# A change to a kernel

A Trainium2 kernel in Tile. Each change is traced through the code before it is run; then its result is given, and at the end why.

## The inputs

From the reference program:

~~~python
kernel_name = 'mk_gnn_preln_d1_gnn_r8_ca77dd'
_drawn_inputs = setup_inputs
def setup_inputs(seed: int=0):
    np.random.seed(seed)
    _w = jnp.asarray
    def _rec_inputs():
        import jax
        import jax.numpy as jnp
        _gk = jax.random.key(seed)
        x = -0.000202 + 1 * jax.random.normal(jax.random.fold_in(_gk, 1), (6250, 128), jnp.float32)
        src = jax.random.randint(jax.random.fold_in(_gk, 2), (200000,), 0, 6250, jnp.int32)
        dst = jnp.minimum((6250 * jax.random.uniform(jax.random.fold_in(_gk, 3), (200000,)) ** 2.0).astype(jnp.int32), 49999)
        _o = jnp.argsort(dst, stable=True)
        src = src[_o]
        dst = dst[_o]
        edge_attr_20 = jax.random.uniform(jax.random.fold_in(_gk, 11), (200000, 20), jnp.float32, 0.0, 1)
        edge_weight1 = jax.random.uniform(jax.random.fold_in(_gk, 13), (200000, 1), jnp.float32, 0.0, 1)
        return (x, src, dst, edge_attr_20, edge_weight1)
    x, src, dst, edge_attr_20, edge_weight1 = _rec_inputs()
    def _L0_gnn_setup():
        import jax, jax.numpy as jnp
        import numpy as np
        N_ATOMS = 6250
        N_PAIRS = 200000
        F = 128
        NF = 128
        RBF = 20
        LOG2 = float(np.log(2.0))
        def shifted_softplus(x):
            return jax.nn.softplus(x) - LOG2
        key = jax.random.key(seed)
        ks = jax.random.split(key, 12)
        inv = lambda n: 1.0 / np.sqrt(n)
        return {'atomic_embedding': jax.random.normal(ks[0], (N_ATOMS, F), jnp.float32), 'pair_indices': jax.random.randint(ks[1], (2, N_PAIRS), 0, N_ATOMS, jnp.int32), 'f_ij': jax.random.uniform(ks[2], (N_PAIRS, RBF), jnp.float32), 'f_ij_cutoff': jax.random.uniform(ks[3], (N_PAIRS, 1), jnp.float32), 'W_in': jax.random.normal(ks[4], (F, NF), jnp.float32) * inv(F), 'W_f1': jax.random.normal(ks[5], (RBF, NF), jnp.float32) * inv(RBF), 'b_f1': jnp.zeros((NF,), jnp.float32), 'W_f2': jax.random.normal(ks[6], (NF, NF), jnp.float32) * inv(NF), 'b_f2': jnp.zeros((NF,), jnp.float32), 'W_o1': jax.random.normal(ks[7], (NF, F), jnp.float32) * inv(NF), 'b_o1': jnp.zeros((F,), jnp.float32), 'W_o2': jax.random.normal(ks[8], (F, F), jnp.float32) * inv(F), 'b_o2': jnp.zeros((F,), jnp.float32)}
    _L0_gnn_all = _L0_gnn_setup()
    _L0_gnn_in = {k: v for k, v in _L0_gnn_all.items() if k in ('W_in', 'W_f1', 'b_f1', 'W_f2', 'b_f2', 'W_o1', 'b_o1', 'W_o2', 'b_o2')}
    del _L0_gnn_all
    return {'x': x, 'src': src, 'dst': dst, 'edge_attr_20': edge_attr_20, 'edge_weight1': edge_weight1, 'L0_gnn_W_in': _L0_gnn_in['W_in'], 'L0_gnn_W_f1': _L0_gnn_in['W_f1'], 'L0_gnn_b_f1': _L0_gnn_in['b_f1'], 'L0_gnn_W_f2': _L0_gnn_in['W_f2'], 'L0_gnn_b_f2': _L0_gnn_in['b_f2'], 'L0_gnn_W_o1': _L0_gnn_in['W_o1'], 'L0_gnn_b_o1': _L0_gnn_in['b_o1'], 'L0_gnn_W_o2': _L0_gnn_in['W_o2'], 'L0_gnn_b_o2': _L0_gnn_in['b_o2']}
def setup_inputs(seed=0):
    import zlib
    import numpy as np
    out = dict(_drawn_inputs(seed))
    spreads = {'L0_gnn_b_f1': (0.0, 0.1),
     'L0_gnn_b_f2': (0.0, 0.1),
     'L0_gnn_b_o1': (0.0, 0.1),
     'L0_gnn_b_o2': (0.0, 0.1)}
    factors = {}
    for name, (base, spread) in spreads.items():
        noise = np.random.default_rng([zlib.crc32(name.encode()), seed]).standard_normal(out[name].shape)
        drawn = base * np.exp(spread * noise) if base else spread * noise
        out[name] = jnp.asarray(drawn.astype(out[name].dtype))
    for name, factor in factors.items():
        out[name] = (out[name] * factor).astype(out[name].dtype)
    return out
~~~

## The kernel

This version passes the check below. Parts that the changes do not touch are left out, as marked.

~~~python
from contextlib import ExitStack
import concourse.bass as bass
import concourse.tile as tile
from concourse import mybir
from concourse._compat import with_exitstack
F32 = mybir.dt.float32
BF16 = mybir.dt.bfloat16
I32 = mybir.dt.int32
I16 = mybir.dt.int16
F16 = mybir.dt.float16
AF = mybir.ActivationFunctionType
ALU = mybir.AluOpType
AX = mybir.AxisListType
PSUM = bass.MemoryType.PSUM
# ... lines 15 to 17 left out
P = 128
SC = 1024
SEG = 512
# ... lines 21 to 23 left out
SLOTS = GRP * CAP + OVC
MP0 = 14
MPS = 3
RND = 4
RKQ = 8
PW = 388
# ... lines 30 to 36 left out
def tile_gnn(ctx: ExitStack, tc: tile.TileContext, x, fB, cT, srcT, srcr, dstr, win_, wf1, wf2, bias, bo1c, wo1,
# ... lines 38 to 45 left out
    FE = RB * BE // P
    NSC = EP // SC
    HALF = NSC // 2
    spread = big(NSC)
    NCH = -(-n_edges // P)
    NQ = -(-NCH // 4)
    NPT = NP // P
    groups = node_groups(NP)
    tgroups = [(g * 512, min(4, (NP - g * 512) // P)) for g in range(-(-NP // 512))]
    NG = len(groups)
    caps = base_caps(NP, NSC)
    ACC_R = NP + P
    ZR = 10 if ACC_R % 10 == 0 else 1
    K1_END, K2_END, K3_END = 2, 8, 140
    Z2, Z3 = [0,0,1,1,2,2,3,3,4,4], [5+2*j for j in range(10)]
    CE = min(128, EP // P)
    GN = NP // GRP
# ... lines 63 to 74 stand in the diff
    dp = ctx.enter_context(tc.tile_pool(name="dp", bufs=1, space=DRAM))
# ... lines 76 to 82 stand in the diff
        a_ = dp.tile([ACC_R, P], F32, name=f"acc{k}")
        accs.append(a_)
    tab = dp.tile([NP * 3, P], BF16, name="tab")
    reld = dp.tile([NSC, SC], BF16, name="reld")
    src16 = dp.tile([NSC, SC], I16, name="src16")
    fsd = dp.tile([NB, 6, RB * BE], BF16, name="fsd")
    dropd = dp.tile([P, EP // P], BF16, name="dropd")
    con = cp.tile([P, 16], F32, name="con")
    loads = {}
    st = {}
    fst = {}
    idt = cp.tile([P, P], F32, name="idt")
    x_sb = cp.tile([P, NPT, P], F32, name="x_sb")
    win_sb = cp.tile([P, P], F32, name="win_sb")
    w1f = wk.tile([K1, P], F32, tag="a", name="w1f")
    w2 = cp.tile([P, P], F32, name="w2")
    bf = cp.tile([3, P], F32, name="bf")
    bo2b = cp.tile([P, P], F32, name="bo2b")
# ... lines 101 to 134 left out
    def prep_stat(g):
# ... lines 136 to 143 left out
        nc.vector.tensor_scalar(var[:, :T], mv[:, :T, 1], EPS, None, op0=ALU.add)
        pst[g] = {"mv": mv, "var": var}
    def prep_rs0(g):
        T = groups[g][1]
        r0 = wk.tile([P, 4], F32, tag="r0", name="r0", bufs=1)
        nc.scalar.activation(r0[:, :T], pst[g]["var"][:, :T], AF.Ln)
        nc.scalar.activation(r0[:, :T], r0[:, :T], AF.Exp, scale=-0.5)
        pst[g]["r0"] = r0
    def prep_norm(g):
        o, T = groups[g]
        rs = wk.tile([P, 4], F32, tag="rs", name="rs", bufs=1)
        r0 = pst[g]["r0"]
        nc.vector.tensor_tensor(rs[:, :T], r0[:, :T], r0[:, :T], op=ALU.mult)
        nc.vector.tensor_tensor(rs[:, :T], rs[:, :T], pst[g]["var"][:, :T], op=ALU.mult)
        nc.vector.tensor_scalar(rs[:, :T], rs[:, :T], -0.5, 1.5, op0=ALU.mult, op1=ALU.add)
        nc.vector.tensor_tensor(rs[:, :T], rs[:, :T], r0[:, :T], op=ALU.mult)
        xn = wk.tile([P, 4, P], F32, tag="rm", name="xn", bufs=1)
        for t in range(T):
            nc.vector.tensor_scalar(xn[:, t], x_sb[:, o // P + t], pst[g]["mv"][:, t, 0:1], rs[:, t:t + 1],
                                    op0=ALU.subtract, op1=ALU.mult)
# ... lines 164 to 170 stand in the diff
    def prep_relu(g):
        T = groups[g][1]
        h = wk.tile([P, 4, P], F32, tag="h", name="h", bufs=1)
        nc.scalar.activation(h[:, :T], pst[g]["hps"][:, :T], AF.Relu)
# ... lines 175 to 181 stand in the diff
    def prep_x1(g):
        T = groups[g][1]
        x3 = wk.tile([P, 4, 3, P], BF16, tag="x3", name="x3", bufs=1)
        nc.scalar.copy(x3[:, :T, 0], pst[g]["xs"][:, :T])
        pst[g]["x3"] = x3
    def prep_rm(g):
        T = groups[g][1]
        rm = wk.tile([P, 4, P], F32, tag="rm", name="rm", bufs=1)
        nc.vector.tensor_tensor(rm[:, :T], pst[g]["xs"][:, :T], pst[g]["x3"][:, :T, 0], op=ALU.subtract)
        pst[g]["rm"] = rm
    def prep_x2(g):
        T = groups[g][1]
        nc.scalar.copy(pst[g]["x3"][:, :T, 1], pst[g]["rm"][:, :T])
    def prep_x3(g):
        o, T = groups[g]
        w = T * P
        x3 = pst[g]["x3"]
# ... lines 199 to 227 left out
    def load_sc(s):
        n = min(SC, NQ * SEG - s * SC)
        pp, hh, nh = s % HALF, s // HALF, n // SEG
        top = caps[s]
        ft = fts[s % len(fts)]
        b, o = s * SC // BE, s * SC % BE
        nc.sync.dma_start(ft[:KF, :n], fsd[b].rearrange("g (r e) -> (g r) e", r=RB)[:, o:o + n])
        sb = ld.tile([P, SC], I16, tag="sb", name="sb")
        nc.sync.dma_start(sb[:, :n], src16[s:s + 1, :n].to_broadcast([P, n]))
        rb = ld.tile([NR, SC], BF16, tag="rb", name="rb")
        nc.sync.dma_start(rb[:, :n], reld[s:s + 1, :n].to_broadcast([NR, n]))
        wn = ld.tile([NR, 2, P], BF16, tag="wn", name="wn")
        _, regs = nc.values_load_multi_w_load_instructions(
            base_i[pp:pp + 1, hh, 0:nh], engines=[SP], min_val=0, max_val=top,
            skip_runtime_bounds_check_because="clamped on the chip to [0, top]")
        for j in range(nh):
            nc.sync.dma_start(wn[:, j, :], tab[bass.ds(regs[j] * 3, NR), :])
        loads[s] = (ft, sb, rb, wn)
# ... lines 246 to 254 stand in the diff
        nc.scalar.activation(e, e, AF.Exp, scale=-1.0)
        st[q]["e"] = e
    def s1_ln(q):
        l = wk.tile([P, 512], F32, tag="l", name="l")
        nc.scalar.activation(l, st[q]["e"], AF.Ln, bias=half, scale=0.5)
        st[q]["l"] = l
    def s1_oh(q):
        rb = loads[q // 2][2]
        j = q % 2
        oh = wk.tile([NR, 512], BF16, tag="oh", name="oh")
        nc.vector.tensor_scalar(oh, rb[:, j * SEG:(j + 1) * SEG], rowid[:NR], None, op0=ALU.is_equal)
        st[q]["oh"] = oh
    def s1_eq(q):
        if q in mpi:
# ... lines 269 to 275 stand in the diff
    def s1_guard(q):
        a = wk.tile([P, 512], F32, tag="a", name="a")
        nc.vector.scalar_tensor_tensor(a, st[q]["z"], 0.0, st[q]["l"], op0=ALU.max, op1=ALU.add)
        st[q]["a"] = a
    def nchunks(q):
        return min(4, NCH - 4 * q)
# ... lines 282 to 293 stand in the diff
            nc.tensor.matmul(W[:, c, :], st[q]["a"][:, c * P:(c + 1) * P], w2, start=False, stop=(c == 3))
        st[q]["W"] = W
    def s2_copy(q):
        xc = wk.tile([P, 4, P], F32, tag="xc", name="xc")
        for c in range(4):
            nc.scalar.mul(xc[:, c, :], st[q]["xg"][:, c, :], cT_sb[:, 4 * q + c:4 * q + c + 1])
        st[q]["xc"] = xc
    def s2_m(q):
        m = ms[q % 3]
        nc.vector.tensor_tensor(m[:, :, :P], st[q]["W"], st[q]["xc"], op=ALU.mult)
        st[q]["m"] = m
    def s3_pe(q):
        if q in mpi:
            return
# ... lines 308 to 329 stand in the diff
        if late.get("jg") != q // 8:
            late["jg"] = q // 8
            late["jd"] = sp_.tile([P, 32], F32, tag="jd", name="jd", bufs=2)
            q8 = q // 8 * 32
            n8 = min(32, EP // P - q8)
            nc.vector.tensor_scalar(late["jd"][:, :n8], srcT_sb[:, q8:q8 + n8], trash, None, op0=ALU.subtract)
        jd = late["jd"][:, 4 * (q % 8):4 * (q % 8) + 4]
        ji = sp_.tile([P, 4], I32, tag="ji", name="ji")
        nc.vector.scalar_tensor_tensor(jf, s[:, :, 128], wgt2, jd, op0=ALU.is_lt, op1=ALU.mult)
        nc.vector.tensor_scalar(ji, jf, trash, None, op0=ALU.add)
        st[q]["ji"] = ji
    def acc_of(k):
        if k < K1_END:
            return 0
        if k < K2_END:
            return k % 2
# ... lines 346 to 351 left out
    def scatter(s, ji):
        k = acc_of(sc_n[0])
        sc_n[0] += 1
        nc.gpsimd.indirect_dma_start(out=accs[k][:, :], out_offset=bass.IndirectOffsetOnAxis(ap=ji, axis=0), in_=s,
                                     in_offset=None, compute_op=ALU.add)
    rk = {}
    mp = {}
    def rank_group(r):
        q0 = mpq[RKQ * r]
        w = 4 * MPS
# ... lines 362 to 367 left out
        G = wk.tile([P, 4 * RKQ, GRP], BF16, tag="G", name="G", bufs=1)
        nc.vector.tensor_tensor(G, ge[:, :, :GRP], ge[:, :, 1:], op=ALU.subtract)
        cnt = wk.tile([P, 4 * RKQ], F32, tag="cnt", name="cnt", bufs=1)
        nc.vector.tensor_reduce(cnt, ge[:, :, 1:GRP], axis=AX.X, op=ALU.add)
        loc = wk.tile([P, 4 * RKQ], F32, tag="loc", name="loc", bufs=1)
        nc.vector.scalar_tensor_tensor(loc, cnt, float(-GN), srcf, op0=ALU.mult, op1=ALU.add)
        ext = wk.tile([P, 4 * RKQ, 3], BF16, tag="ext", name="ext")
        nc.vector.tensor_copy(ext[:, :, 0], loc)
        nc.vector.tensor_tensor(ext[:, :, 1], loc, ext[:, :, 0], op=ALU.subtract)
        nc.vector.tensor_copy(ext[:, :, 2], cnt)
        rk[r] = {"G": G, "cnt": cnt, "ext": ext}
    def before_me(ps_t, src, w):
        n = src.shape[1]
        nc.tensor.matmul(ps_t, tri, src, start=True, stop=False)
        o = ps_t.rearrange("p (j c) -> p j c", c=4 * w)
        v = src.rearrange("p (j c) -> p j c", c=4 * w)
# ... lines 384 to 390 stand in the diff
        pr = wk.tile([P, 4 * RKQ, GRP], F32, tag="pr", name="pr", bufs=1)
        nc.vector.tensor_tensor(pr, rk[r]["ps"][:, :4 * RKQ * GRP].rearrange("p (x g) -> p x g", g=GRP), rk[r]["G"],
                                op=ALU.mult)
        rank = wk.tile([P, 4 * RKQ], F32, tag="rank", name="rank", bufs=1)
        nc.vector.tensor_reduce(rank, pr, axis=AX.X, op=ALU.add)
        ov = wk.tile([P, 4 * RKQ], BF16, tag="ov", name="ov", bufs=1)
# ... lines 397 to 403 stand in the diff
        q0 = mpq[RKQ * r]
        w = 4 * MPS
        po = rk[r]["po"][:, :4 * RKQ]
        ov = rk[r]["ov"]
        a = wk.tile([P, 4 * RKQ], F32, tag="ra", name="ra", bufs=1)
        nc.vector.scalar_tensor_tensor(a, rk[r]["cnt"], float(CAP), rk[r]["rank"], op0=ALU.mult, op1=ALU.add)
        t = wk.tile([P, 4 * RKQ], F32, tag="rt", name="rt", bufs=1)
        nc.vector.scalar_tensor_tensor(t, po, float(GRP * CAP), a, op0=ALU.add, op1=ALU.subtract)
        nc.vector.tensor_tensor(t, t, ov, op=ALU.mult)
        nc.vector.tensor_tensor(a, a, t, op=ALU.add)
        nc.vector.scalar_tensor_tensor(t, po, float(OVC), ov, op0=ALU.is_ge, op1=ALU.mult)
        pos = wk.tile([P, 4 * RKQ], F32, tag="pos", name="pos")
        nc.vector.scalar_tensor_tensor(pos, t, 4096.0, a, op0=ALU.mult, op1=ALU.add)
        d = dropT[:, 4 * q0:4 * q0 + w * RKQ].rearrange("p (j c) -> p j c", c=w)[:, :, :4]
        nc.vector.tensor_copy(d, t.rearrange("p (j c) -> p j c", c=4))
        rk[r] = {"pos": pos, "ext": rk[r]["ext"]}
    def perm_oh(q):
        r, j = divmod(mpi[q], RKQ)
        pm = wk.tile([P, 4, SLOTS], BF16, tag="pm", name="pm")
# ... lines 423 to 432 stand in the diff
        pt = mp[q]["pt"]
        if k == 1:
            rem = wk.tile([P, 4, P], F32, tag="rem", name="rem", bufs=1)
            nc.vector.tensor_tensor(rem, st[q]["m"][:, :, :P], pt[:, :, :P], op=ALU.subtract)
            mp[q]["rem"] = rem
            r, j = divmod(mpi[q], RKQ)
            nc.vector.tensor_copy(pt[:, :, 3 * P:3 * P + 3], rk[r]["ext"][:, 4 * j:4 * j + 4])
        else:
# ... lines 441 to 447 stand in the diff
        mp[q]["q", s] = t
    def perm_out(q, s):
        if s == 0:
            mp[q]["ms"] = wk.tile([P, 4, PW], BF16, tag="ms", name="mst", bufs=2 * RND)
        nc.scalar.copy(mp[q]["ms"][:, s, :3 * P + 3], mp[q].pop(("q", s))[:, :3 * P + 3])
    def perm_loc(q):
        lo = wk.tile([P, 4], F32, tag="lo", name="lo", bufs=2 * RND)
        nc.vector.tensor_tensor(lo, mp[q]["ms"][:, :, 3 * P], mp[q]["ms"][:, :, 3 * P + 1], op=ALU.add)
# ... lines 456 to 462 stand in the diff
            pt = mp[q]["pt"][:, c]
            nc.tensor.matmul(o[:, :P + 3], w, pt[:, 2 * P:3 * P + 3], start=(c == 0), stop=False)
            nc.tensor.matmul(o[:, :P], w, pt[:, P:2 * P], start=False, stop=False)
            nc.tensor.matmul(o[:, :P], w, pt[:, :P], start=False, stop=(c == 3))
        mp[q]["po"] = t
    def over_out(q):
        h = mpi[q] % 2 * OVC
        mo = mos[mpi[q] // 2 % 2]
        nc.scalar.copy(mo[h:h + OVC, :P + 3], mp[q].pop("po")[h:h + OVC, :P + 3])
    def over_idx(q):
        mo = mos[mpi[q] // 2 % 2]
        so = sp_.tile([P, 2], F32, tag="ovs", name="ovs", bufs=2)
        nc.vector.scalar_tensor_tensor(so[:, 0:1], mo[:, P + 2:P + 3], float(GN), mo[:, P:P + 1], op0=ALU.mult,
                                       op1=ALU.add)
        nc.vector.tensor_tensor(so[:, 1:2], so[:, 0:1], mo[:, P + 1:P + 2], op=ALU.add)
        dg = wk.tile([P, P], F32, tag="dg", name="dg", bufs=1)
# ... lines 479 to 485 stand in the diff
        eq = wk.tile([P, P], F32, tag="oeq", name="oeq", bufs=1)
# ... lines 487 to 493 stand in the diff
        s = sp_.tile([P, 132], F32, tag="os", name="os", bufs=2)
        nc.scalar.copy(s, mp[q].pop("sum")[:, :132])
        mp[q]["os"] = s
    def over_ji(q):
        s, so = mp[q]["os"], mp[q]["so"]
        jd = sp_.tile([P, 2], F32, tag="ojd", name="ojd", bufs=2)
        nc.vector.tensor_scalar(jd[:, 0:1], so[:, 1:2], trash, None, op0=ALU.subtract)
        nc.vector.scalar_tensor_tensor(jd[:, 1:2], s[:, 131:132], wgt2, jd[:, 0:1], op0=ALU.is_lt, op1=ALU.mult)
        ji = sp_.tile([P, 1], I32, tag="oji", name="oji", bufs=2)
        nc.vector.tensor_scalar(ji, jd[:, 1:2], trash, None, op0=ALU.add)
        mp[q]["ji"] = ji
    def over_scatter(q):
        scatter(mp[q]["os"][:, :P], mp[q]["ji"][:, 0:1])
    def unit_oh(r, s):
        for q in mpq[r * RND:(r + 1) * RND]:
            so = wk.tile([P, GN], BF16, tag="so", name="so", bufs=RND + 1)
            nc.vector.tensor_scalar(so, iot, mp[q]["lo"][:, s:s + 1], None, op0=ALU.is_equal)
            mp[q]["oh"] = so
    un = {}
# ... lines 513 to 519 stand in the diff
            for k in range(3):
                for g in range(2):
                    v = slice(g * CAP, (g + 1) * CAP)
                    nc.tensor.matmul(ts[g][:, :HN], mp[q]["ms"][v, s, k * P:(k + 1) * P],
                                     mp[q]["oh"][v, h * HN:(h + 1) * HN], start=(q == qs[0] and k == 0),
                                     stop=(q == qs[-1] and k == 2))
        un[r, s, h] = ts
    def unit_evac(r, s, h):
        for g, t in enumerate(un.pop((r, s, h))):
            o = (2 * s + g) * GN + h * HN
            v = accT[:, o:o + HN]
            if r == 0:
                nc.vector.tensor_copy(v, t[:, :HN])
            else:
                nc.vector.tensor_tensor(v, t[:, :HN], v, op=ALU.add)
    def s3_scatter(q):
        if q in mpi:
            return
        for c in range(nchunks(q)):
            scatter(st[q]["s"][:, c, :P], st[q]["ji"][:, c:c + 1])
        del st[q]
    idx = {}
    late = {}
    def load_idx(s):
        dst_sb = wk.tile([HALF, SC], I32, tag="pm", name="dst_sb")
        nc.sync.dma_start(dst_sb, dstr[s * HALF:(s + 1) * HALF])
        src_i = wk.tile([HALF, SC], I32, tag="pm", name="src_i")
        nc.sync.dma_start(src_i, srcr[s * HALF:(s + 1) * HALF])
        idx[s] = (dst_sb, src_i)
    def src_cols(a, b):
        t_ = wk.tile([P, b - a], I32, tag="pt", name="srci")
        nc.sync.dma_start(t_, srcT[:, a:b])
        nc.gpsimd.tensor_copy(srcT_sb[:, a:b], t_)
    def src_cast(s, eng):
        s16 = wk.tile([HALF, SC], I16, tag="pt", name="s16")
        eng.tensor_copy(s16, idx[s][1])
        nc.sync.dma_start(src16[s * HALF:(s + 1) * HALF, :], s16)
    with tc.manual_schedule():
# ... lines 558 to 590 left out
        def split3(dst, src, rows, c0, tag):
# ... lines 592 to 598 left out
            for k in range(1, 3):
                nc.vector.scalar_tensor_tensor(dst, p[:, k], con[:rows, c0 + k:c0 + k + 1], dst, op0=ALU.mult,
                                               op1=ALU.add)
        def rel(s):
# ... lines 603 to 609 left out
            rel_b = wk.tile([HALF, SC], BF16, tag="pt", name="rel_b")
# ... lines 611 to 622 left out
        prep_relu(0)
# ... lines 624 to 627 left out
        prep_x1(0)
# ... lines 629 to 649 left out
        if NQ > 2:
# ... lines 651 to 656 left out
        def at(i, point, fn, *a):
            hooks.setdefault((i, point), []).append((fn, a))
        def run(i, point):
            for fn, a in hooks.pop((i, point), []):
                fn(*a)
# ... lines 662 to 666 left out
        if spread:
            at(3, "D2", rel_ext, 0, rel0)
# ... lines 669 to 676 left out
        if spread:
            at(12, "L", load_idx, 1)
            at(14, "D2", second_half)
        else:
            load_idx(1)
            second_half()
        for j in range(ZR):
            at(Z2[j] if spread else 0, "L", zero_piece, nc.sync, 2, j)
        for j in range(ZR):
            at(Z3[j] if spread else 0, "L", zero_piece, nc.sync, 3, j)
        for g in range(1, NG):
            if not spread:
                xt_load(g)
                for fn in (prep_stat, prep_rs0, prep_norm, prep_tp, prep_relu, prep_mm, prep_x1, prep_rm, prep_x2,
                           prep_x3):
                    fn(g)
                continue
            t0 = prep_start(g)
            at(t0 - 3, "L", xt_load, g)
            at(t0 - 1, "D2", prep_stat, g)
# ... lines 697 to 705 stand in the diff
        for b in range(1, NB):
            t0 = 2 if b == 1 else 8 * b - 8
            if b > 1:
                at(max(0, t0 - 3), "L", fb_load, b)
            at(t0, "A1", fb_1, b)
# ... lines 711 to 717 stand in the diff
            nc.sync.dma_start(wo1_sb, wo1)
            nc.sync.dma_start(wo2_sb, wo2)
        def late_bias():
# ... lines 721 to 729 stand in the diff
            nc.sync.dma_start(t_[:, :T], accs[0][o:o + T * P, :].rearrange("(t p) f -> p t f", p=P))
# ... lines 731 to 737 stand in the diff
        def r0_add(g):
            o, T = tgroups[g]
            v = accT[:, o:o + T * P]
            u = pst["p", g].rearrange("p t f -> p (t f)")[:, :T * P]
            nc.vector.tensor_tensor(v, u, v, op=ALU.add)
        def x_bias(t):
            n = min(4, NPT - t)
            v = x_sb[:, t:t + n]
# ... lines 746 to 755 stand in the diff
            at(min(i + 2, NQ + 3), "PE2", r0_tp, g)
            at(min(i + 3, NQ + 4), "D1", r0_add, g)
# ... lines 758 to 810 stand in the diff
            if 0 <= i - 1 < NQ:
                s2_m(i - 1)
            if 0 <= i - 2 < NQ:
                s3_pe(i - 2)
                s3_copy(i - 2, 0)
# ... lines 816 to 826 stand in the diff
    dmax = cp.tile([P, 1], F32, name="dmax")
    nc.vector.tensor_reduce(dmax, dropT, axis=AX.X, op=ALU.max)
# ... lines 829 to 835 stand in the diff
    nc.vector.tensor_reduce(flag1, fps[:, 0:5], axis=AX.X, op=ALU.max)
    flagi = cp.tile([1, 1], I32, name="flagi")
    nc.vector.tensor_scalar(flagi, flag1, 0.0, float(NCH), op0=ALU.is_gt, op1=ALU.mult)
    trips = nc.values_load(flagi, min_val=0, max_val=NCH, skip_runtime_bounds_check_because="0 or the number of chunks")
    with tc.For_i(0, trips, 1) as ci:
        dcol = wk.tile([P, 1], I32, bufs=1, tag="dcol", name="dcol")
        nc.sync.dma_start(dcol, dstr.rearrange("s (e o) -> (s e) o", o=1)[bass.ds(ci * P, P), :])
        rcol = wk.tile([P, 1], BF16, bufs=1, tag="rcol", name="rcol")
        nc.sync.dma_start(rcol, reld.rearrange("s (e o) -> (s e) o", o=1)[bass.ds(ci * P, P), :])
        scol = wk.tile([P, 1], I32, bufs=1, tag="scol", name="scol")
        nc.sync.dma_start(scol, srcr.rearrange("s (e o) -> (s e) o", o=1)[bass.ds(ci * P, P), :])
        ccol = wk.tile([P, 1], F32, bufs=1, tag="ccol", name="ccol")
        nc.sync.dma_start(ccol, cT[:, bass.ds(ci, 1)])
        xcol = wk.tile([P, 1], BF16, bufs=1, tag="xcol", name="xcol")
        nc.sync.dma_start(xcol, dropd[:, bass.ds(ci, 1)])
        sb = wk.tile([P, P], I32, bufs=1, tag="rem", name="fsb")
        nc.sync.dma_start(sb, srcr.rearrange("s e -> (s e)")[bass.ds(ci * P, P)].unsqueeze(0).to_broadcast([P, P]))
        ft = wk.tile([P, P], BF16, tag="oh", name="fft")
        nc.vector.memset(ft[96:P, :], 1.0)
        fsel = fsd.rearrange("b g (r e) -> b (g r) e", r=RB)
        nc.sync.dma_start(ft[:KF, :], fsel[bass.ds(ci // (BE // P), 1), :, bass.ds((ci % (BE // P)) * P, P)]
                          .rearrange("o m e -> (o m) e"))
        x3 = wk.tile([P, 3, P], BF16, tag="pt", name="fx3")
        nc.gpsimd.indirect_dma_start(out=x3.rearrange("p k f -> p (k f)"), out_offset=None,
                                     in_=tab.rearrange("(n k) f -> n (k f)", k=3),
                                     in_offset=bass.IndirectOffsetOnAxis(ap=dcol[:, 0:1], axis=0))
        ok = wk.tile([P, 4], F32, bufs=1, tag="ok", name="ok")
        nc.vector.tensor_scalar(ok[:, 0:1], rcol, float(WIN), None, op0=ALU.is_ge)
        nc.vector.tensor_scalar(ok[:, 1:2], rcol, 0.0, None, op0=ALU.is_lt)
        nc.vector.tensor_tensor(ok[:, 2:3], ok[:, 0:1], ok[:, 1:2], op=ALU.add)
        nc.vector.scalar_tensor_tensor(ok[:, 3:4], ok[:, 2:3], xcol, ccol, op0=ALU.max, op1=ALU.mult)
# ... lines 867 to 873 stand in the diff
        nc.scalar.activation(e, e, AF.Exp, scale=-1.0)
# ... lines 875 to 889 stand in the diff
        dlt = wk.tile([P, 2], F32, bufs=1, tag="dlt", name="dlt")
        nc.vector.tensor_scalar(dlt[:, 0:1], scol, trash, None, op0=ALU.subtract)
        nc.vector.scalar_tensor_tensor(dlt[:, 1:2], pp[:, 128:129], wgt2, dlt[:, 0:1], op0=ALU.is_lt, op1=ALU.mult)
        ji = wk.tile([P, 1], I32, bufs=1, tag="fji", name="fji")
        nc.vector.tensor_scalar(ji, dlt[:, 1:2], trash, None, op0=ALU.add)
        nc.gpsimd.indirect_dma_start(out=accs[1][:, :], out_offset=bass.IndirectOffsetOnAxis(ap=ji[:, 0:1], axis=0),
                                     in_=s, in_offset=None, compute_op=ALU.add)
    edge.close()
    la = ctx.enter_context(tc.tile_pool(name="la", bufs=TAIL_AHEAD + 2))
    tk = ctx.enter_context(tc.tile_pool(name="tk", bufs=3))
    pt = ctx.enter_context(tc.tile_pool(name="pt", bufs=2, space=PSUM))
    with tc.manual_schedule():
        tl = {}
        TG = len(tgroups)
        def t_load(g, k):
            o, T = tgroups[g]
            t_ = la.tile([P, 4, P], F32, tag=f"a{k}", name="ta_in")
            nc.sync.dma_start(t_[:, :T], accs[k][o:o + T * P, :].rearrange("(t p) f -> p t f", p=P))
            tl.setdefault(g, {})[k] = t_
        def t_sum1(g):
            T = tgroups[g][1]
            a2 = tl[g][2]
            nc.gpsimd.tensor_tensor(a2[:, :T], a2[:, :T], tl[g][3][:, :T], op=ALU.add)
        def t_sum2(g):
# ... lines 914 to 916 left out
            eng.tensor_tensor(a1[:, :T], a1[:, :T], tl[g][2][:, :T], op=ALU.add)
        def t_tp(g):
            tp = pt.tile([P, 4, P], F32, tag="tp", name="tp")
            for t in range(tgroups[g][1]):
                nc.tensor.transpose(tp[:, t, :], tl[g][1][:, t, :], idt)
            tl[g]["tp"] = tp
        def t_cp(g):
            o, w = tgroups[g][0], tgroups[g][1] * P
            oT = tk.tile([P, 512], F32, tag="oT", name="oT")
            nc.vector.tensor_tensor(oT[:, :w], tl[g]["tp"].rearrange("p t f -> p (t f)")[:, :w], accT[:, o:o + w],
                                    op=ALU.add)
            tl[g]["oT"] = oT
        def t_z(g):
            w = tgroups[g][1] * P
            z = pt.tile([P, 512], F32, tag="z", name="tz", bufs=4)
# ... lines 932 to 942 left out
        def t_act(g):
            w = tgroups[g][1] * P
            a = tk.tile([P, 512], F32, tag="a", name="ta")
            nc.vector.scalar_tensor_tensor(a[:, :w], tl[g]["z"][:, :w], nbo1, tl[g]["l"][:, :w], op0=ALU.max,
                                           op1=ALU.add)
            tl[g]["act"] = a
        def t_y(g):
            y = pt.tile([P, 4, P], F32, tag="y", name="ty")
# ... lines 951 to 953 left out
        def t_out(g):
# ... lines 955 to 957 left out
            nc.vector.tensor_tensor(y[:, :T], tl[g]["y"][:, :T], x_sb[:, o // P:o // P + T, :], op=ALU.add)
# ... lines 959 to 968 left out
        for j in range(-1, TG + 4):
            if TAIL_AHEAD <= j + TAIL_AHEAD < TG:
                for k in (1, 2, 3):
                    t_load(j + TAIL_AHEAD, k)
            if j + 1 < TG:
                t_sum1(j + 1)
                t_sum2(j + 1)
            if 0 <= j < TG:
                t_tp(j)
            if 0 <= j - 1 < TG:
                t_cp(j - 1)
                t_z(j - 1)
            if 0 <= j - 3 < TG:
                t_act(j - 3)
                t_y(j - 3)
            if 0 <= j - 1 < TG:
                t_ln(j - 1)
# ... lines 986 to 992 stand in the diff
    return [(0, first // P)] + [(o, min(2, (n - o) // P)) for o in range(first, n, 256)]
def big(n_sc):
    return n_sc >= 64
def prep_start(g):
    return 6 + PREP_GAP * (g - 1)
def base_caps(n, n_sc):
    groups = node_groups(n)
    caps = []
    for s in range(n_sc):
        ready = n
        if big(n_sc) or s < 2:
            for g in range(1, len(groups)):
                if prep_start(g) + 3 >= 2 * s - 4:
                    ready = groups[g][0]
                    break
        caps.append(ready - WIN)
    return caps
def _layout(inputs):
# ... lines 1011 to 1017 left out
    be = 4 * SC
# ... lines 1019 to 1024 left out
    dstp = np.pad(dst, (0, pad), mode="edge")
# ... lines 1026 to 1077 left out
~~~

## The check

Each version is built for the chip and then run in the instruction-level simulator with its race detector on. The run must end, and the outputs must be finite and agree with the reference within bounds. A version can fail by a data race, a semaphore race, a deadlock, NaN or inf, wrong values, a read of memory that it has not written, or a refusal by the build. The simulator fills memory that was never written with NaN and refuses most reads of bytes that still belong to an earlier tile. Tile gives a tile its slot at its first write; tiles of one tag take their slots in the order in which the code first writes them, while other ready work may be reordered; a deadlock over slots is found when the kernel is built. The race detector takes semaphore waits and drains, with what follows from them, as order. Queue order serves between TensorE's matmuls and transposes, except in the row-tile case below; on another engine it does not order a compute instruction's write after an earlier compute instruction's read, whatever the distance. It also counts as data races, when nothing orders them, two engines on one PSUM bank and 32-partition quadrant, reads included; two matmuls from different row tiles of one tiling mode into one bank and quadrant; and two Pool instructions in which different Q7 cores both read or both write the same 16 partitions, the cores being counted from each operand's start partition. A wait on an engine's compute instruction covers its earlier compute instructions. Most reads of SBUF or PSUM bytes last written under another tensor's name are refused, padding included.

## Change 1, to the kernel above

~~~diff
--- before.py
+++ after.py
@@ -63,12 +63,12 @@
     HN = GN // 2
     mpq = sorted_quads(NQ)
     mpi = {q: n for n, q in enumerate(mpq)}
-    scat = [0] * (NQ + 8)
+    scat = [0] * (NQ + 12)
     for q in range(NQ):
         if q not in mpi:
-            scat[q + 2] += min(4, NCH - 4 * q)
+            scat[q + 3] += min(4, NCH - 4 * q)
     for q in mpq[1::2]:
-        scat[q + 6] += 1
+        scat[q + 9] += 1
     RET = max(120, sum(scat) - 64)
     ret_at = min(i for i in range(len(scat)) if sum(scat[:i + 1]) >= RET)
     cp = ctx.enter_context(tc.tile_pool(name="cp", bufs=1))
@@ -76,7 +76,7 @@
     edge = ctx.enter_context(ExitStack())
     ld = edge.enter_context(tc.tile_pool(name="ld", bufs=3))
     wk = edge.enter_context(tc.tile_pool(name="wk", bufs=2))
-    sp_ = edge.enter_context(tc.tile_pool(name="sp", bufs=4))
+    sp_ = edge.enter_context(tc.tile_pool(name="sp", bufs=5))
     ps = edge.enter_context(tc.tile_pool(name="ps", bufs=2, space=PSUM))
     accs = []
     for k in range(NACC):
@@ -164,7 +164,7 @@
         pst[g]["xn"] = xn
     def prep_tp(g):
         T = groups[g][1]
-        hps = ps.tile([P, 4, P], F32, tag="P", name="hps")
+        hps = ps.tile([P, 4, P], F32, tag="B", name="hps", bufs=4)
         for t in range(T):
             nc.tensor.transpose(hps[:, t, :], pst[g]["xn"][:, t, :], idt)
         pst[g]["hps"] = hps
@@ -175,7 +175,7 @@
         pst[g]["h"] = h
     def prep_mm(g):
         T = groups[g][1]
-        xps = ps.tile([P, 4, P], F32, tag="P", name="xps")
+        xps = ps.tile([P, 4, P], F32, tag="B", name="xps", bufs=4)
         for t in range(T):
             nc.tensor.matmul(xps[:, t, :], pst[g]["h"][:, t, :], win_sb, start=True, stop=True)
         pst[g]["xs"] = xps
@@ -246,9 +246,9 @@
     def s1_pe(q):
         ft = loads[q // 2][0]
         j = q % 2
-        z = ps.tile([P, 512], F32, tag="z", name="z", bufs=1)
+        z = ps.tile([P, 512], F32, tag="A", name="z", bufs=4)
         nc.tensor.matmul(z, ws, ft[:K1, j * SEG:(j + 1) * SEG], start=True, stop=True)
-        st[q] = {"z": z}
+        st.setdefault(q, {})["z"] = z
     def s1_exp(q):
         e = wk.tile([P, 512], F32, tag="e", name="e")
         nc.scalar.activation(e, st[q]["z"], AF.Abs)
@@ -269,7 +269,7 @@
             return
         sb = loads[q // 2][1]
         j = q % 2
-        eq = wk.tile([P, 4, P], F32, tag="eq", name="eq", bufs=3)
+        eq = wk.tile([P, 4, P], F32, tag="eq", name="eq")
         nc.vector.tensor_tensor(eq, sb[:, j * SEG:(j + 1) * SEG].rearrange("p (c i) -> p c i", c=4),
                                 srcT_sb[:, q * 4:q * 4 + 4].unsqueeze(2).to_broadcast([P, 4, P]), op=ALU.is_equal)
         st[q]["eq"] = eq
@@ -282,12 +282,12 @@
     def s2_pe_x(q):
         wn = loads[q // 2][3]
         j = q % 2
-        xg = ps.tile([P, 4, P], F32, tag="xg", name="xg", bufs=1)
+        xg = ps.tile([P, 4, P], F32, tag="A", name="xg", bufs=4)
         for c in range(4):
             nc.tensor.matmul(xg[:, c, :], st[q]["oh"][:, c * P:(c + 1) * P], wn[:, j, :], start=True, stop=True)
         st[q]["xg"] = xg
     def s2_pe_w(q):
-        W = ps.tile([P, 4, P], F32, tag="W", name="W", bufs=1)
+        W = ps.tile([P, 4, P], F32, tag="A", name="W", bufs=4)
         nc.tensor.matmul(W.rearrange("p c f -> p (c f)"), ones3[:, :P], b2rep.rearrange("k c f -> k (c f)"),
                          start=True, stop=False)
         for c in range(4):
@@ -308,22 +308,19 @@
         m = st[q]["m"]
         st[q]["p"] = []
         for h in range(2):
-            pp = ps.tile([P, 2, 256], F32, tag="P", name="pp")
+            pp = ps.tile([P, 2, 256], F32, tag="B", name="pp", bufs=4)
             for c in range(2):
                 k = 2 * h + c
                 nc.tensor.matmul(pp[:, c, :129], st[q]["eq"][:, k, :], m[:, k, :129], start=True, stop=True)
             st[q]["p"].append(pp)
     def s3_copy(q, h):
         if q in mpi:
-            if h == 0:
-                part_cast(q, 0)
             return
         if h == 0:
             st[q]["s"] = sp_.tile([P, 4, 132], F32, tag="s", name="s")
         nc.scalar.copy(st[q]["s"][:, 2 * h:2 * h + 2, :129], st[q]["p"][h][:, :, :129])
     def s3_idx(q):
         if q in mpi:
-            part_rem(q, 1)
             return
         s = st[q]["s"]
         jf = sp_.tile([P, 4], F32, tag="jf", name="jf")
@@ -384,7 +381,7 @@
         for k in range(1, 4):
             nc.tensor.matmul(o[:, :, k * w:], onesb, v[:, :, :(4 - k) * w], start=False, stop=(k == 3))
     def rank_count(r):
-        t = ps.tile([P, 512], F32, tag="dn", name="rkp", bufs=3)
+        t = ps.tile([P, 512], F32, tag="B", name="rkp", bufs=4)
         before_me(t[:, :4 * RKQ * GRP], rk[r]["G"].rearrange("p x g -> p (x g)"), GRP)
         rk[r]["ps"] = t
     def rank_own(r):
@@ -397,7 +394,7 @@
         nc.vector.tensor_scalar(ov, rank, float(CAP), None, op0=ALU.is_ge)
         rk[r]["rank"], rk[r]["ov"] = rank, ov
     def rank_over(r):
-        t = ps.tile([P, 512], F32, tag="dn", name="rko", bufs=3)
+        t = ps.tile([P, 512], F32, tag="B", name="rko", bufs=4)
         before_me(t[:, :4 * RKQ], rk[r]["ov"], 1)
         rk[r]["po"] = t
     def rank_slot(r):
@@ -423,10 +420,10 @@
         for c in range(4):
             nc.vector.tensor_scalar(pm[:, c], iot[:, :SLOTS], rk[r]["pos"][:, 4 * j + c:4 * j + c + 1], None,
                                     op0=ALU.is_equal)
-        mp[q] = {"pm": pm}
+        mp.setdefault(q, {})["pm"] = pm
     def part_cast(q, k):
         if k == 0:
-            mp[q]["pt"] = wk.tile([P, 4, PW], BF16, tag="pt", name="pt")
+            mp.setdefault(q, {})["pt"] = wk.tile([P, 4, PW], BF16, tag="pt", name="pt")
         src_ = st[q]["m"][:, :, :P] if k == 0 else mp[q]["rem"]
         nc.scalar.copy(mp[q]["pt"][:, :, k * P:(k + 1) * P], src_)
     def part_rem(q, k):
@@ -441,7 +438,7 @@
             nc.vector.tensor_tensor(pt[:, :, 2 * P:3 * P], mp[q]["rem"], pt[:, :, P:2 * P], op=ALU.subtract)
             del st[q]
     def permute(q, s):
-        t = ps.tile([P, 512], F32, tag="dn", name="pq", bufs=3)
+        t = ps.tile([P, 512], F32, tag="B", name="pq", bufs=4)
         for c in range(4):
             nc.tensor.matmul(t[:, :3 * P + 3], mp[q]["pm"][:, c, s * P:(s + 1) * P], mp[q]["pt"][:, c, :3 * P + 3],
                              start=(c == 0), stop=(c == 3))
@@ -456,7 +453,7 @@
         mp[q]["lo"] = lo
     def over_pe(q):
         h = mpi[q] % 2 * OVC
-        t = ps.tile([P, 512], F32, tag="dn", name="po", bufs=3)
+        t = ps.tile([P, 512], F32, tag="B", name="po", bufs=4)
         o = t[h:h + OVC]
         for c in range(4):
             w = mp[q]["pm"][:, c, GRP * CAP:]
@@ -479,7 +476,7 @@
         nc.vector.tensor_scalar(dg, idt, so[:, 1:2], None, op0=ALU.mult)
         mp[q]["so"], mp[q]["dg"] = so, dg
     def over_row(q):
-        t = ps.tile([P, 512], F32, tag="dn", name="orow", bufs=3)
+        t = ps.tile([P, 512], F32, tag="B", name="orow", bufs=4)
         nc.tensor.matmul(t[:, :P], onesf, mp[q]["dg"], start=True, stop=True)
         mp[q]["row"] = t
     def over_eq(q):
@@ -487,7 +484,7 @@
         nc.vector.tensor_scalar(eq, mp[q].pop("row")[:, :P], mp[q]["so"][:, 1:2], None, op0=ALU.is_equal)
         mp[q]["eq"] = eq
     def over_sum(q):
-        t = ps.tile([P, 512], F32, tag="dn", name="osum", bufs=3)
+        t = ps.tile([P, 512], F32, tag="B", name="osum", bufs=4)
         nc.tensor.matmul(t[:, :132], mp[q]["eq"], mos[mpi[q] // 2 % 2][:, :132], start=True, stop=True)
         mp[q]["sum"] = t
     def over_copy(q):
@@ -513,7 +510,7 @@
     def unit_pe(r, s, h):
         ts = []
         for g in range(2):
-            t = ps.tile([P, 512], F32, tag="dn", name="un", bufs=3)
+            t = ps.tile([P, 512], F32, tag="B", name="un", bufs=4)
             ts.append(t)
         qs = mpq[r * RND:(r + 1) * RND]
         for q in qs:
@@ -697,9 +694,9 @@
             at(t0, "A1", prep_rs0, g)
             at(t0, "D2", prep_norm, g)
             at(t0 + 1, "PE2", prep_tp, g)
-            at(t0 + 2, "A1", prep_relu, g)
+            at(t0 + 2, "A0", prep_relu, g)
             at(t0 + 2, "PE2", prep_mm, g)
-            at(t0 + 3, "A1", prep_x1, g)
+            at(t0 + 3, "A0", prep_x1, g)
             at(t0 + 3, "D1", prep_rm, g)
             at(t0 + 3, "A2", prep_x2, g)
             at(t0 + 3, "D2", prep_x3, g)
@@ -711,7 +708,7 @@
             at(t0, "D2", fb_2, b)
             at(t0 + 1, "A1", fb_3, b)
             at(t0 + 1, "D2", fb_4, b)
-        mid = NQ // 2 if spread else 0
+        mid = NQ // 6 * 3 if spread else 0
         def late_loads():
             nc.sync.dma_start(bo2b, bias[1:2, :].to_broadcast([P, P]))
             nc.sync.dma_start(bo1_sb, bo1c)
@@ -721,9 +718,11 @@
             nc.vector.tensor_scalar(nbo1, bo1_sb, -1.0, None, op0=ALU.mult)
             bb = wk.tile([P, 4, P], F32, tag="rm", name="bb", bufs=1)
             nc.vector.tensor_copy(bb[:, 0], bo1_sb.to_broadcast([P, P]))
-            bps = ps.tile([P, 4, P], F32, tag="P", name="bps")
+            bps = ps.tile([P, 4, P], F32, tag="B", name="bps", bufs=4)
             nc.tensor.matmul(bps[:, 0], bb[:, 0], wo2_sb, start=True, stop=True)
-            nc.vector.tensor_tensor(bo2b, bo2b, bps[:, 0], op=ALU.add)
+            late["bps"] = bps
+        def late_add():
+            nc.vector.tensor_tensor(bo2b, bo2b, late["bps"][:, 0], op=ALU.add)
         def r0_load(g):
             o, T = tgroups[g]
             t_ = wk.tile([P, 4, P], F32, tag="pm", name="r0t")
@@ -731,7 +730,7 @@
             pst["r", g] = t_
         def r0_tp(g):
             T = tgroups[g][1]
-            tp = ps.tile([P, 4, P], F32, tag="dn", name="rtp", bufs=3)
+            tp = ps.tile([P, 4, P], F32, tag="B", name="rtp", bufs=4)
             for t in range(T):
                 nc.tensor.transpose(tp[:, t, :], pst["r", g][:, t, :], idt)
             pst["p", g] = tp
@@ -746,10 +745,11 @@
             nc.vector.tensor_tensor(v, v, bo2b.unsqueeze(1).to_broadcast([P, n, P]),
                                     op=ALU.add)
         at(mid, "L", late_loads)
-        at(mid + 2 if spread else 0, "D2", late_bias)
+        at(mid + 6 if spread else 0, "PE2", late_bias)
+        at(mid + 7 if spread else 0, "D1", late_add)
         for t in range(0, NPT, 4):
             i = mid + 8 * (t // 4) if spread else 0
-            at(min(i + 4, NQ + 1), "D2", x_bias, t)
+            at(min(i + 9, NQ + 1), "D2", x_bias, t)
         for g in range(len(tgroups)):
             i = ret_at + 3 + g
             at(min(i, NQ + 2), "L", r0_load, g)
@@ -758,53 +758,63 @@
         for r in range(len(mpq) // RKQ):
             i = mpq[RKQ * r]
             at(i - 4, "D2", rank_group, r)
-            at(i - 3, "PE2", rank_count, r)
-            at(i - 3, "D2", rank_own, r)
-            at(i - 2, "PE2", rank_over, r)
-            at(i - 2, "D2", rank_slot, r)
+            at(i - 2, "PE2", rank_count, r)
+            at(i - 1, "D1", rank_own, r)
+            at(i, "PE2", rank_over, r)
+            at(i + 1, "D1", rank_slot, r)
         for q in mpq:
-            at(q + 1, "D2", perm_oh, q)
+            at(q + 2, "A2", part_cast, q, 0)
+            at(q + 2, "D2", part_rem, q, 1)
+            at(q + 2, "D2", perm_oh, q)
             at(q + 3, "A1", part_cast, q, 1)
-            at(q + 3, "D1", part_rem, q, 2)
+            at(q + 3, "D2", part_rem, q, 2)
             for s in range(4):
-                at(q + 3 + s // 2, "PE2", permute, q, s)
-                at(q + 3 + s // 2, "A2", perm_out, q, s)
+                at(q + 4 + s // 2, "PE2", permute, q, s)
+                at(q + 5 + s // 2, "A0", perm_out, q, s)
             at(q + 4, "PE2", over_pe, q)
-            at(q + 4, "A2", over_out, q)
-            at(q + 4, "D2", perm_loc, q)
+            at(q + 5, "A0", over_out, q)
+            at(q + 6, "D1", perm_loc, q)
             if mpi[q] % 2:
-                at(q + 5, "D1", over_idx, q)
-                at(q + 5, "PE2", over_row, q)
-                at(q + 5, "D2", over_eq, q)
-                at(q + 6, "PE2", over_sum, q)
-                at(q + 6, "A2", over_copy, q)
-                at(q + 6, "D2", over_ji, q)
-                at(q + 6, "S", over_scatter, q)
+                at(q + 5, "D2", over_idx, q)
+                at(q + 6, "PE2", over_row, q)
+                at(q + 7, "D1", over_eq, q)
+                at(q + 8, "PE2", over_sum, q)
+                at(q + 9, "A0", over_copy, q)
+                at(q + 9, "D1", over_ji, q)
+                at(q + 9, "S", over_scatter, q)
         for r in range(len(mpq) // RND):
             i = mpq[RND * r + RND - 1]
             for u in range(8):
                 s, h = divmod(u, 2)
-                k = i + 6 + u // 2 * MPS + u % 2
+                k = i + 8 + u // 2 * MPS + u % 2
                 if h == 0:
                     at(k - 1, "D2", unit_oh, r, s)
                 at(k, "PE2", unit_pe, r, s, h)
                 at(k + 1, "D0", unit_evac, r, s, h)
-        for i in range(NQ + 5):
+        s1_pe(0)
+        for i in range(NQ + 6):
             if i % 2 == 0 and i // 2 + 2 <= (NQ - 1) // 2:
                 load_sc(i // 2 + 2)
             run(i, "L")
+            run(i, "A0")
             run(i, "D0")
+            if 0 <= i - 3 < NQ:
+                s3_idx(i - 3)
             if i < NQ:
-                s1_pe(i)
-                s1_exp(i)
-                s1_ln(i)
                 s1_oh(i)
-                s1_eq(i)
-            run(i, "A1")
+            if 0 <= i - 1 < NQ:
+                s1_eq(i - 1)
             run(i, "D1")
             if 0 <= i - 1 < NQ:
                 s2_pe_x(i - 1)
                 s2_pe_w(i - 1)
+            if i + 1 < NQ:
+                s1_pe(i + 1)
+            if i < NQ:
+                s1_exp(i)
+                s1_ln(i)
+            run(i, "A1")
+            if 0 <= i - 1 < NQ:
                 s2_copy(i - 1)
             if i < NQ:
                 s1_guard(i)
@@ -816,11 +826,9 @@
                 s3_copy(i - 2, 1)
             run(i, "PE2")
             run(i, "A2")
-            if 0 <= i - 2 < NQ:
-                s3_idx(i - 2)
             run(i, "D2")
-            if 0 <= i - 2 < NQ:
-                s3_scatter(i - 2)
+            if 0 <= i - 3 < NQ:
+                s3_scatter(i - 3)
             run(i, "S")
         assert not hooks, hooks.keys()
     nc.sync.dma_start(dropd, dropT)
@@ -829,7 +837,7 @@
     flagf = cp.tile([HALF, 4], F32, name="flagf")
     nc.vector.tensor_scalar(flagf[:, 0:2], ext[:, 0:2], float(WIN), None, op0=ALU.is_ge)
     nc.vector.tensor_scalar(flagf[:, 2:4], ext[:, 2:4], 0.0, None, op0=ALU.is_lt)
-    fps = ps.tile([1, 8], F32, tag="xg", name="fps", bufs=1)
+    fps = ps.tile([1, 8], F32, tag="A", name="fps", bufs=4)
     nc.tensor.matmul(fps[:, 0:4], onesc[:HALF], flagf, start=True, stop=True)
     nc.tensor.matmul(fps[:, 4:5], onesc, dmax, start=True, stop=True)
     flag1 = cp.tile([1, 1], F32, name="flag1")
@@ -867,7 +875,7 @@
         xw = wk.tile([P, P], F32, bufs=1, tag="rm", name="fxw")
         nc.vector.tensor_tensor(xw, x3[:, 0], x3[:, 1], op=ALU.add)
         nc.vector.tensor_tensor(xw, xw, x3[:, 2], op=ALU.add)
-        z = ps.tile([P, P], F32, tag="z", name="fz", bufs=1)
+        z = ps.tile([P, P], F32, tag="A", name="fz", bufs=4)
         nc.tensor.matmul(z, ws, ft[:K1, :], start=True, stop=True)
         e = wk.tile([P, P], F32, tag="e", name="fe")
         nc.scalar.activation(e, z, AF.Abs)
@@ -875,15 +883,15 @@
         nc.scalar.activation(e, e, AF.Ln, bias=half, scale=0.5)
         a = wk.tile([P, P], F32, tag="a", name="fa")
         nc.vector.scalar_tensor_tensor(a, z, 0.0, e, op0=ALU.max, op1=ALU.add)
-        W = ps.tile([P, P], F32, tag="W", name="fW", bufs=1)
+        W = ps.tile([P, P], F32, tag="A", name="fW", bufs=4)
         nc.tensor.matmul(W, ones3[:, :P], b2rep[:, 0, :], start=True, stop=False)
         nc.tensor.matmul(W, a, w2, start=False, stop=True)
         m = wk.tile([P, 132], F32, tag="xc", name="fm")
         nc.vector.tensor_copy(m[:, 128:129], wgt)
         nc.vector.scalar_tensor_tensor(m[:, :P], W, ok[:, 3:4], xw, op0=ALU.mult, op1=ALU.mult)
-        eq = wk.tile([P, P], F32, bufs=3, tag="eq", name="feq")
+        eq = wk.tile([P, P], F32, tag="eq", name="feq")
         nc.vector.tensor_tensor(eq, sb, scol.to_broadcast([P, P]), op=ALU.is_equal)
-        pp = ps.tile([P, 132], F32, tag="P", name="fpp")
+        pp = ps.tile([P, 132], F32, tag="B", name="fpp", bufs=4)
         nc.tensor.matmul(pp[:, :129], eq, m[:, :129], start=True, stop=True)
         s = wk.tile([P, P], F32, tag="l", name="fs")
         nc.scalar.copy(s, pp[:, :P])
@@ -986,7 +994,7 @@
             if 0 <= j - 4 < TG:
                 t_out(j - 4)
 def sorted_quads(nq):
-    qs = list(range(MP0, nq - 13, MPS))
+    qs = list(range(MP0, nq - 15, MPS))
     return qs[:len(qs) // RKQ * RKQ]
 def node_groups(n):
     first = min(EARLY_N, n)
~~~

### Trace

**Step 1: the diff in order.**
- `scat` grows to `NQ + 12`; its indices become q+3 and q+9.
- Pool `sp` goes from 4 to 5 slots.
- PSUM tags z, xg, W become A (4 slots); P and dn become B (4 slots).
- `eq` goes from 3 slots to 2.
- `s1_pe` runs one trip early through `st.setdefault`; `mp` is filled by `setdefault` too.
- `part_cast(q,0)` and `part_rem(q,1)` become hooks.
- A point "A0" is added; the hooks that read PSUM now stand one trip after its write, at A0, D0 or D1.
- `late_bias` is split into `late_bias` and `late_add`.
- `s3_idx` and `s3_scatter` lag by 3; the loop runs `NQ + 6` trips.
- Fallback tags are renamed; `sorted_quads` stops at nq-15.

**Step 2: sizes.** NCH = 1563 and NQ = 391. NSC is about 196, so `spread` holds; this matters because without spread `late_add` (D1) would precede `late_bias` (PE2) in trip 0. mpq is 14, 17, ..., 371, 120 entries, all 2 mod 3. PSUM needs 4 + 4 banks of 2 KiB, exactly the eight that exist. The slot total before was 1+1+1+2+3 = 8 as well.

**Step 3: tag A.** Write order is z0, z1, then per trip i: xg(i-1), W(i-1), z(i+1). Four tiles earlier than xg(i) is z(i), read by `s1_exp(i)` and `s1_guard(i)` in trip i. Before W(i) it is xg(i-1), read by `s2_copy(i-1)` in trip i. Before z(i+2) it is W(i-1), read by `s2_m(i-1)` in trip i. All these reads stand in an earlier trip than the new write. `s1_pe(i+1)` needs loads[(i+1)//2]; for i=1 that is loads[1], and the loop itself begins loading at 2, so 0 and 1 come from the left-out prologue. Tag A closes.

**Step 4: loads.** `load_sc(i//2+2)` on even i takes the `sb` slot of s = i/2-1, whose last reader `s1_eq(i-1)` is now later in trip i. Can the SP queue then block for ever? `s1_eq(i-1)` needs only `sb` of the older load and `srcT_sb`; the DVE work before it (D0, `s3_idx`, `s1_oh`) uses older loads and older PE results. `wn` waits for `s2_pe_x(i-1)`, which nothing from this load feeds. No cycle.

**Step 5: SBUF slots.** eq(q) is written in trip q+1 and read by `s3_pe` in q+2; eq(q+2) comes in q+3, so two slots serve. `oh` and `a` cross one trip with two slots. m is `ms[q % 3]`, read in q+2 (`part_cast`, `part_rem`), rewritten by `s2_m(q+3)` in q+4. pm is written in q+2 and last read in q+5; pm(q+6) comes in q+8. pt has the same span. rem lives from q+2 to q+3, one slot, next in q+5. `mst` has 8 slots: allocated q+5, last read at q+27 for the first quad of a round, slot reused at q+29. lo: written q+6, last read q+25, reused q+30. `so` has 5 slots: four are written at k-1, read at k and k+1, next at k+2. SBUF growth is one `s` slot of 2112 bytes plus small ones, against 2048 bytes freed by `eq`.

**Step 6: order of the mp chain.** For q = 14: rank_group 10, rank_count PE2 12, rank_own D1 13, rank_over PE2 14, rank_slot D1 15, perm_oh D2 16. Cast 0 is A2 16, rem 1 D2 16, cast 1 A1 17, rem 2 D2 17, permute PE2 18 and 19, perm_out A0 19 and 20, perm_loc D1 20. `unit_oh` for round 0 (last quad 23) is D2 30, after its lo in 29. over_out A0 q+5, over_idx D2 q+5, over_row q+6, over_eq D1 q+7, over_sum q+8, over_copy A0 q+9, over_ji D1 q+9, scatter q+9. `mos` is rewritten at q+14 at the earliest. Every reader follows its writer.

**Step 7: tag B, the tight place.** By i mod 3:
- 0: two pp, then rank_count at times, two permutes, over_pe.
- 1: no pp (i-2 is an mp quad), then over_sum (odd mpi), two permutes, two un.
- 2: two pp, then rank_over at times, over_row (odd), two un.

Can a write wait on a reader that itself waits for that write? `unit_pe` is the risk: un1's first matmul stands before un0's later ones, and D0 of the next trip reads un0 on DVE before any D1 reader. If un1 had to wait for a D1 reader, DVE and PE would lock.

Residue 1, five tiles: un1 waits for over_sum or a permute, both evacuated by ACT in A0 of the next trip, which depends on no later PE or DVE work. It clears.

Residue 2: the candidates are all DVE readers. over_row falls at 20+3n, n odd, so 5 mod 6; rank_over at 14+24r, so 2 mod 6. They never meet. A prep tile or r0_tp with one of them and two un makes four, which fits once the pp tiles are copied by ACT.

Residue 0: a fifth tile waits on an ACT reader of a permute. It clears.

**Step 8: could prep and r0_tp meet there?** Scatters total 1083 + 60 = 1143, RET is 1079. The remainder after trip 377 is 3 + 60 + 1 = 64, so ret_at = 377 and r0_tp runs in trips 382 to 394, r0_add to 395, within 0..396. Prep ends far earlier unless PREP_GAP, left out, is large. With r0_tp, over_row's last trip is 377, so residue 2 holds three.

**Step 9: scatter count.** `s3_scatter(i-3)` issues at q+3 and `over_scatter` at q+9, matching `scat`. Scatters up to RET precede the r0 loads. sp's `s` is written in q+2 and read in q+3.

**Step 10: `late_bias`.** mid is 391//6*3 = 195, so bb is written at PE2 of 201 in the one-slot tag "rm". A deadlock would need prep's `rm` alive then, t0+3 = 201, so PREP_GAP·(g-1) = 192. With groups of 256 nodes g is at most about 24; a gap of 8 would need g = 25. PREP_GAP is left out, so this is unproven yet unlikely. late_add D1 202 precedes the first x_bias at 204; bo2b arrived in 195.

**Step 11: prep.** hps PE2 t0+1, relu A0 t0+2, xps PE2 t0+2, x1 A0 and rm D1 t0+3, before x2 and x3. The point at which `tab` is written does not move.

**Step 12: weighing.** No fault was found. The riskiest new access is un1's slot in tag B; `at(q + 9, "A0", over_copy, q)` and the A0 `perm_out` release it on ACT, and the parity of `if mpi[q] % 2:` keeps over_row away from rank_over. A slot deadlock would be the next likeliest outcome. The forecast is that the version passes.

Verdict before the run: it passes the check (chance of passing: 80 in 100).

### Result

The version passed the check. It also gave the right result on a Trainium2 chip.

## Why change 1 passed

A near version deadlocked:

~~~text
DeadlockException: Deadlock detected!
Tile wn_19572 (needed by I-19578, InstDMACopy from kernel.py::244) is waiting for a slot of tag 'wn' (without tag= or offset=, a tile's tag is its name) of pool 'ld' (bufs=3); all of that tag's slots are held by wn_18951, wn_19160, wn_19367.
Tile bps_19563 (needed by I-19564, InstMatmult from kernel.py::722) is waiting for a slot of tag 'B' of pool 'ps' (bufs=4); all of that tag's slots are held by orow_19532, un_19534, un_19535, xps_19529.
If the tiles on a line above must be live at the same time, raise bufs= for their tag or give some of them another tag.
  line 1079, in kernel: with tile.TileContext(nc) as tc:
~~~

From that version to this one:

~~~diff
--- before.py
+++ after.py
@@ -709,5 +709,5 @@
             at(t0 + 1, "A1", fb_3, b)
             at(t0 + 1, "D2", fb_4, b)
-        mid = NQ // 2 if spread else 0
+        mid = NQ // 6 * 3 if spread else 0
         def late_loads():
             nc.sync.dma_start(bo2b, bias[1:2, :].to_broadcast([P, P]))
@@ -721,5 +721,7 @@
             bps = ps.tile([P, 4, P], F32, tag="B", name="bps", bufs=4)
             nc.tensor.matmul(bps[:, 0], bb[:, 0], wo2_sb, start=True, stop=True)
-            nc.vector.tensor_tensor(bo2b, bo2b, bps[:, 0], op=ALU.add)
+            late["bps"] = bps
+        def late_add():
+            nc.vector.tensor_tensor(bo2b, bo2b, late["bps"][:, 0], op=ALU.add)
         def r0_load(g):
             o, T = tgroups[g]
@@ -744,8 +746,9 @@
                                     op=ALU.add)
         at(mid, "L", late_loads)
-        at(mid + 2 if spread else 0, "D2", late_bias)
+        at(mid + 6 if spread else 0, "PE2", late_bias)
+        at(mid + 7 if spread else 0, "D1", late_add)
         for t in range(0, NPT, 4):
             i = mid + 8 * (t // 4) if spread else 0
-            at(min(i + 4, NQ + 1), "D2", x_bias, t)
+            at(min(i + 9, NQ + 1), "D2", x_bias, t)
         for g in range(len(tgroups)):
             i = ret_at + 3 + g
~~~

The weak place is the bias tile `bps` in PSUM tag B, which has four slots. In the near version `late_bias` wrote `bps` and at once queued its add on VectorE, at "D2" of trip 197 (`mid` is 195).

The message lists B's holders: `orow_19532`, `un_19534`, `un_19535`, `xps_19529`. Trip 197 is 5 mod 6, so `over_row` and two `un` fall there. The xps is likely that trip's prep tile. All four are still read on VectorE in trip 198, by `over_eq` at D1, `unit_evac` at D0 and `prep_rm` at D1. Those reads are queued behind the add, which waits for the `bps` matmul, which waits for one of their slots. The `wn` wait is likely a follow-on: its readers, the `s2_pe_x` matmuls, queue behind `bps` on TensorE.

This version places `at(mid + 6 if spread else 0, "PE2", late_bias)` in trip 201, where no `un` or `orow` is written, and `at(mid + 7 if spread else 0, "D1", late_add)` in trip 202. Trip 200's `un` tiles are evacuated at D0 of 201, before the add. The two `pp` are released by ScalarE, leaving `bps`, two permutes and `po`: four tiles, as the printed hooks show. The slot limit comes from the code and the message; the queue cycle follows from the code.

The trace in hindsight. Step 7 comes nearest: it names four B tiles at residue 2 with VectorE readers, the set in the message. It never counts `bps`, and step 10 tests only `bb`'s "rm" slot and the add's place before `x_bias`, so the riskiest tile was missed and step 12 named un1 instead.

Step 7 is false in "a fifth tile waits on an ACT reader of a permute": at residue 0 the fifth tile is `over_pe`, without `rank_count`, and it can take a slot of `pp`, freed by `s3_copy` in the same trip.

Steps 8 and 10 rested on the left-out PREP_GAP. The xps in the message likely puts a prep at t0 = 195, with its rm in trip 198; the pass settles that no slot cycle was built at 201.

To carry over. When PSUM tags are merged into one small ring, count the one-off tiles too, in their own trip, and check that a tile's reader is not queued on an engine ahead of the reads that must free its slot.
